# A change to a kernel

A Trainium2 kernel in Tile for eight cores. Each change is traced through the code before it is run; then its result is given, and at the end why.

## The inputs

From the reference program:

~~~python
kernel_name = 'mk_vit_tower_cls_d1_tok_img1024_r4_1d1ebd'
~~~

The reference program's inputs, by name, type and shape, before any split over the cores:

~~~text
x: bfloat16 [32, 256, 256, 1]
cls_tok: bfloat16 [1, 1, 256]
L0_tok_Wa: bfloat16 [1024, 1]
L0_tok_ba: bfloat16 [1]
L0_tok_Wd1: bfloat16 [3072, 3]
L0_tok_bd1: bfloat16 [3]
L0_tok_Wd2: bfloat16 [12288, 3]
L0_tok_bd2: bfloat16 [3]
L0_tok_Wd3: bfloat16 [49152, 3]
L0_tok_bd3: bfloat16 [3]
L0_attn_w_qkv: bfloat16 [256, 16, 192]
L0_attn_b_qkv: bfloat16 [16, 192]
L0_attn_w_out: bfloat16 [16, 64, 256]
L0_attn_b_out: bfloat16 [256]
L0_ffn_w_gate: bfloat16 [1024, 256]
L0_ffn_w_up: bfloat16 [1024, 256]
L0_ffn_w_down: bfloat16 [256, 1024]
~~~

## The kernel

This version passes the check below. Parts that the changes do not touch are left out, as marked.

~~~python
import math
import ml_dtypes
import numpy as np
import concourse.bass as bass
from concourse import mybir
from concourse.libnrt import (
    PhysicalAddress,
    get_dma_mask_from_physical,
    logical_to_physical_core_id,
)
BF = mybir.dt.bfloat16
F32 = mybir.dt.float32
F16 = mybir.dt.float16
I32 = mybir.dt.int32
A = mybir.AluOpType
F = mybir.ActivationFunctionType
X = mybir.AxisListType.X
NBF = ml_dtypes.bfloat16
EPS = 1e-5
MAGIC = 1536.0
NH, DH, S = 16, 64, 256
SCALE = 1.0 / math.sqrt(192.0)
FORCE_FALLBACK = False
WARM = 1
POOL_E = ((2, 6), (1, 3, 6))
def input_shard_spec():
    ranks = ("core_a", "core_b", "hbm")
    return {
        "x": (ranks, None, None, None),
        "L0_ffn_w_gate": (ranks, None),
        "L0_ffn_w_up": (ranks, None),
        "L0_ffn_w_down": (None, ranks),
    }
def _slopes8():
    start = 2.0 ** (-(2.0 ** (-(math.log2(NH) - 3))))
    return np.array([8.0 * start * start**i for i in range(NH)], np.float64)
def _tables():
# ... lines 38 to 48 left out
    E = np.zeros((128, NH, 384), np.float64)
# ... lines 50 to 72 left out
    D = np.where(kk <= qq, (kk - qq).astype(np.float32), np.float32(-1e30))
# ... lines 74 to 78 left out
def kernel(tc, ins, outs):
    nc = tc.nc
    out = outs[0]
    V, P, AC, T, SP = nc.vector, nc.gpsimd, nc.scalar, nc.tensor, nc.sync
# ... lines 83 to 87 left out
    with es:
        pp = es.enter_context(tc.tile_pool(name="persist", bufs=1))
        psx = ExitStack()
        ps = psx.enter_context(tc.tile_pool(name="ps", bufs=1, space=bass.MemoryType.PSUM))
        def pt_(tag, bufs, shape, dt=F32):
            return ps.tile(list(shape), dt, name="p" + tag, tag=tag, bufs=bufs)
        def big(shape=(128, 2, 512), dt=F32):
            return pt_("S", 2, shape, dt)
        def bq(shape=(128, 512), dt=F32):
            return pt_("q", 2, shape, dt)
        def po(shape, dt=F32):
            return pt_("o", 1, shape, dt)
        def sm(shape, dt=F32):
            return pt_("t", 1, shape, dt)
        idb = pp.tile([128, 128], BF, name="idb")
        idf = pp.tile([128, 128], F16, name="idf")
        idff = pp.tile([128, 128], F32, name="idff")
        blk = pp.tile([128, 128], F32, name="blk")
        lsc = pp.tile([128, 4], F32, name="lsc")
        psm = pp.tile([128, 128], BF, name="psm")
        pdf = pp.tile([128, 128], BF, name="pdf")
        sgn = pp.tile([128, 1], F32, name="sgn")
        ones = pp.tile([128, 128], F32, name="ones")
        cosT = pp.tile([128, S], BF, name="cosT")
        sinT = pp.tile([128, S], BF, name="sinT")
        W = pp.tile([128, 3, 2, 1024], BF, name="W")
        Wo = pp.tile([128, 8, 256], BF, name="Wo")
        W8 = pp.tile([128, 8, 768], BF, name="W8")
        wsh = pp.tile([128, 768], BF, name="wsh")
        sums8 = pp.tile([128, 8, 3], F32, name="sums8")
        hT = pp.tile([128, 2, 4, S], BF, name="hT")
        QR = pp.tile([128, 4, 2, 2, 1024], BF, name="QR")
        VV = pp.tile([128, 4, 2, NH, 65], BF, name="VV")
        E = pp.tile([128, NH, 384], BF, name="E")
        bvob = pp.tile([1, 256], BF, name="bvob")
        onb = pp.tile([1, 128], BF, name="onb")
        resid = pp.tile([128, 8, 256], BF, name="resid")
        bT = pp.tile([128, 3, 8], F32, name="bT")
        bTb = pp.tile([128, 8], BF, name="bTb")
        bvo = pp.tile([128, 256], F32, name="bvo")
        bob = pp.tile([128, 256], BF, name="bob")
        Kc = pp.tile([128, 8], BF, name="Kc")
        KB = pp.tile([128, 8, 16], BF, name="KB")
        vcT = pp.tile([128, 8], BF, name="vcT")
        vrow = pp.tile([1, 1024], BF, name="vrow")
        Vblk = pp.tile([128, NH, 65], BF, name="Vblk")
        mk = pp.tile([128, 8, 16], F32, name="mk")
        mh = pp.tile([16, 16], F32, name="mh")
        Ecls = pp.tile([16, S], BF, name="Ecls")
        Pc = pp.tile([128, 4, S], BF, name="Pc")
        wsc = pp.tile([128, 3], F32, name="wsc")
        wds = pp.tile([128, 3], F32, name="wds")
        rz = pp.tile([128, 4, 4, 2, 4], F32, name="rz")
        U = pp.tile([128, 36], F32, name="U")
        eps8 = pp.tile([128, 8], F32, name="eps8")
        nhalf = pp.tile([128, 8], F32, name="nhalf")
        mgc = pp.tile([128, 1], F32, name="mgc")
        clsr = pp.tile([1, 256], BF, name="clsr")
        hTc = pp.tile([128, 2], BF, name="hTc")
        hTcb = pp.tile([128, 2, 16], BF, name="hTcb")
        def dma(o, i, eng=SP):
            return eng.dma_start(out=o, in_=i)
        pw_ = es.enter_context(tc.tile_pool(name="phB", bufs=1))
        pc_ = es.enter_context(tc.tile_pool(name="phC", bufs=1))
        ar = es.enter_context(tc.tile_pool(name="area", bufs=1))
        def at_(off, shape, dt, name, bufs=1):
            return ar.tile(list(shape), dt, name=name, tag=name, bufs=bufs, offset=off)
# ... lines 155 to 157 left out
        def load_x(hf, engs):
            for b in range(2):
                dma(Xt[hf][64 * b : 64 * b + 64].rearrange("p r c -> p (r c)"), xr[2 * hf + b], engs[b])
# ... lines 161 to 164 left out
        War = pw_.tile([128, 32], BF, name="War")
        bdr = pw_.tile([128, 3, 3], BF, name="bdr")
        bar = pw_.tile([128, 1], BF, name="bar")
        brv = pw_.tile([8, 2, 64], BF, name="brv")
        brq = pw_.tile([8, 2, 128], BF, name="brq")
# ... lines 170 to 207 left out
        def load_E(n):
            dma(E[:, 4 * n : 4 * n + 4].rearrange("p h n -> p (h n)"), tab["E"][:, 1536 * n : 1536 * n + 1536])
# ... lines 210 to 223 left out
        TK = {}
        def cols(L, SD, e):
            lv = L[:].rearrange("p (t s) r c -> p t s r c", s=2)
            e.tensor_tensor(lv[:, 0], SD[:, :, :, 0::2], SD[:, :, :, 1::2], A.add)
            e.tensor_tensor(lv[:, 1], SD[:, :, :, 0::2], SD[:, :, :, 1::2], A.subtract)
        def tk_analysis(hf):
            B_ = P if hf else V
# ... lines 231 to 237 left out
            def rows(SD, src):
                B_.tensor_tensor(SD[:, 0], src[:, 0::2, :], src[:, 1::2, :], A.add)
                B_.tensor_tensor(SD[:, 1], src[:, 0::2, :], src[:, 1::2, :], A.subtract)
# ... lines 241 to 245 left out
        def tk_level3(hf):
            o0, L1, L2, L3, SD3 = TK[hf]
            p3 = bq([128, 2, 64])
            T.matmul(p3[:, 0, :], psm[:], L2[:, 0, 0, :], start=True, stop=True)
            T.matmul(p3[:, 1, :], pdf[:], L2[:, 0, 0, :], start=True, stop=True)
            AC.activation(SD3[:, :, 0, :], p3[:], F.Copy)
            cols(L3, SD3, V)
            TK[hf] = (o0, L1, L2, L3)
        def tk_logits(hf):
            o0, L1, L2, L3 = TK[hf]
            part = pw_.tile([128, 10], F32, name=f"part{hf}")
            lg = pw_.tile([128, 3, 3], F32, name=f"lg{hf}")
            if hf:
                jks = [at_(o0 + 6 * K1, [128, 768], BF, "jk1")] * 10
            else:
                big_ = at_(43 * K1, [128, 3, 768], BF, "jk0a")
                sml_ = at_(10 * K1, [128, 896], BF, "jk0b")
# ... lines 263 to 269 left out
            pl = bq([128, 10])
            T.matmul(pl[:], blk[:], part[:], start=True, stop=True)
            la = pw_.tile([128, 1], F32, name=f"la{hf}")
            V.tensor_tensor(lg[:], pl[:, 0:9].rearrange("p (a b) -> p a b", a=3), bdr[:], A.add)
            V.tensor_tensor(la[:], pl[:, 9:10], bar[:], A.add)
            mx = pw_.tile([128, 3], F32, name=f"mx{hf}")
            V.tensor_reduce(mx[:], lg[:], X, A.max)
            V.tensor_tensor(lg[:], lg[:], mx[:].unsqueeze(2).to_broadcast([128, 3, 3]), A.subtract)
            ex = pw_.tile([128, 3, 4], F32, name=f"ex{hf}")
            ea = pw_.tile([128, 1], F32, name=f"ea{hf}")
            AC.activation(ea[:], la[:], F.Exp, scale=-1.0)
            AC.activation(ex[:, :, 1:4], lg[:], F.Exp)
            sme = pw_.tile([128, 4], F32, name=f"sme{hf}")
            V.tensor_scalar(sme[:, 3:4], ea[:], 1.0, None, A.add)
            V.reduce_sum(sme[:, 0:3], ex[:, :, 1:4], axis=X)
            rs = pw_.tile([128, 4], F32, name=f"rs{hf}")
            V.reciprocal(rs[:], sme[:])
            V.tensor_tensor(rs[:], rs[:], lsc[:], A.mult)
            wt = pw_.tile([128, 3, 4], F32, name=f"wt{hf}")
# ... lines 289 to 292 left out
        def tk_synth(hf, part=None):
            o0, L1, L2, L3, wt = TK[hf]
            def synth(L, lev, R, C, dst, oSY):
                if part != 2:
                    SY = at_(o0 + oSY, [128, 2, R, 2, C], BF, f"SY{lev}{hf}")
                    av, hd = L[:, 0::2], L[:, 1::2]
                    V.tensor_tensor(SY[:, :, :, 0, :], av, hd, A.add)
                    V.tensor_tensor(SY[:, :, :, 1, :], av, hd, A.subtract)
                    SYt[lev, hf] = SY
                    if part == 1:
                        return
                SY = SYt[lev, hf]
                lo = SY[:, 0].rearrange("p r e c -> p (r e) c")
                hi = SY[:, 1].rearrange("p r e c -> p (r e) c")
                V.tensor_tensor(dst[:, :, 0::2], lo, hi, A.add)
                V.tensor_tensor(dst[:, :, 1::2], lo, hi, A.subtract)
            if part in (None, 0):
                for bi in (1, 2, 3):
                    AC.activation(L1[:, bi], L1[:, bi], F.Copy, scale=wt[:, 0, bi : bi + 1])
                V.tensor_tensor(L3[:, :, 0, :], L3[:, :, 0, :], wt[:, 2, :].unsqueeze(2).to_broadcast([128, 4, 32]), A.mult)
                SY3 = at_(o0 + 5120, [128, 2, 1, 32], BF, f"SY3{hf}")
                V.scalar_tensor_tensor(SY3[:], L3[:, 1::2], sgn[:, 0:1], L3[:, 0::2], A.mult, A.add)
                V.tensor_tensor(L2[:, 1:4, 0, :], L2[:, 1:4, 0, :], wt[:, 1, 1:4].unsqueeze(2).to_broadcast([128, 3, 64]), A.mult)
                V.tensor_tensor(L2[:, 0, :, 0::2], SY3[:, 0], SY3[:, 1], A.add)
                V.tensor_tensor(L2[:, 0, :, 1::2], SY3[:, 0], SY3[:, 1], A.subtract)
                synth(L2, 1, 1, 64, L1[:, 0], 4096)
                if part == 0:
                    return
            if part == 1:
                synth(L1, 0, 2, 128, None, 0)
                return
            rec = at_(o0 + 6 * K1, [128, 4, 256], BF, f"rec{hf}")
            synth(L1, 0, 2, 128, rec, 0)
# ... lines 326 to 330 left out
        def tk_ln(hf):
            o0, rec = TK[hf]
            st = pw_.tile([128, 4, 6], F32, name=f"st{hf}")
            mv = pw_.tile([128, 4, 2], F32, name=f"mv{hf}")
# ... lines 335 to 338 left out
            rst = pw_.tile([128, 4], F32, name=f"rst{hf}")
            AC.activation(rst[:], mv[:, :, 1], F.Ln, bias=eps8[:, 0:1])
            AC.activation(rst[:], rst[:], F.Exp, scale=-0.5)
            hln = at_(o0 + 8 * K1, [128, 4, 256], BF, f"hln{hf}")
            for r in range(4):
                V.tensor_scalar(hln[:, r, :], rec[:, r, :], mv[:, r, 0:1], rst[:, r : r + 1], A.subtract, A.mult)
            return hln
        def tk_lnt(hf, hln):
            pt = bq([128, 2, 4, 128], BF)
            for f in range(2):
                for r in range(4):
                    T.transpose(pt[:, f, r, :], hln[:, r, 128 * f : 128 * f + 128], idb[:])
            for f in range(2):
                o_ = hT[:, f, 2 * hf : 2 * hf + 2].rearrange("p b (g r) -> p b g r", r=4)
                i_ = pt[:, f].rearrange("p r (b g) -> p b g r", b=2)
                if f == 0:
                    V.tensor_copy(o_, i_)
                else:
                    AC.activation(o_, i_, F.Copy)
        def bias_t():
            for t in range(3):
                pt = sm([128, 8], BF)
                T.transpose(pt[:], brq[:, t] if t < 2 else brv[:].rearrange("p e f -> p (e f)"), idb[0:8, 0:8])
                AC.activation(bT[:, t, :], pt[:], F.Copy)
            AC.activation(bTb[:], bT[:, 2, :], F.Copy)
        def w_perm(t):
            for k in range(2):
                for e in range(2):
                    o_ = W[:, t, k, :].rearrange("p (g e h d) -> p g e h d", g=4, e=2, h=4)[:, :, e]
                    i_ = Wraw[:, t, k, :].rearrange("p (g h e d) -> p g h e d", g=4, h=4, e=2)[:, :, :, e]
                    if t:
                        P.tensor_copy(o_, i_)
                    else:
                        AC.activation(o_, i_, F.Copy)
        def cls1():
            bvw = at_(10 * K1, [128, 8, 128], BF, "bvw")
            P.tensor_copy(bvw[:], bTb[:].unsqueeze(2).to_broadcast([128, 8, 128]))
            pb = po([128, 256])
            for j in range(8):
                T.matmul(pb[:], bvw[:, j, :], Wo[:, j, :], start=(j == 0), stop=(j == 7))
            V.tensor_tensor(bvo[:], pb[:], bob[:], A.add)
            V.tensor_copy(bvob[:], bvo[0:1, :])
        def resid_bias(i):
            P.tensor_tensor(resid[:, i, :], resid[:, i, :], bvo[:], A.add)
        def cls0():
            stc = pw_.tile([1, 6], F32, name="stc")
            mvc = pw_.tile([1, 2], F32, name="mvc")
            V.bn_stats(stc[:], clsr[:])
            V.bn_aggr(mvc[:], stc[:])
            rsc = pw_.tile([1, 1], F32, name="rsc")
            AC.activation(rsc[:], mvc[:, 1:2], F.Ln, bias=eps8[0:1, 0:1])
            AC.activation(rsc[:], rsc[:], F.Exp, scale=-0.5)
            hc = pw_.tile([1, 256], BF, name="hc")
            V.tensor_scalar(hc[:], clsr[:], mvc[:, 0:1], rsc[:, 0:1], A.subtract, A.mult)
# ... lines 393 to 397 left out
        def cls2():
            pk = po([128, 2, 8])
            for t in range(2):
                for j in range(8):
                    c0 = 128 * j if t else 128 * (2 * (j % 4) + j // 4)
                    for k in range(2):
                        T.matmul(pk[:, t, j : j + 1], W[:, t + 1, k, c0 : c0 + 128], hTc[:, k : k + 1], start=(k == 0), stop=(k == 1))
            V.tensor_tensor(Kc[:], pk[:, 0, :], bT[:, 1, :], A.add)
            V.tensor_tensor(vcT[:], pk[:, 1, :], bT[:, 2, :], A.add)
            V.tensor_tensor(KB[:], mk[:], Kc[:].unsqueeze(2).to_broadcast([128, 8, 16]), A.mult)
        def cls3():
            for n in range(2):
                pv = po([16, 512])
                for k in range(2):
                    T.matmul(pv[:], hTcb[:, k, :], W[:, 2, k, 512 * n : 512 * n + 512], start=(k == 0), stop=(k == 1))
                AC.activation(vrow[:, 512 * n : 512 * n + 512], pv[0:1, :], F.Copy)
                V.tensor_tensor(Vblk[0:16, 8 * n : 8 * n + 8, 0:64], pv[:].rearrange("p (h d) -> p h d", h=8), mh[:, 8 * n : 8 * n + 8].unsqueeze(2).to_broadcast([16, 8, 64]), A.mult)
            V.tensor_copy(Vblk[0:16, :, 64], mh[:])
        def wt_sums(cw):
            wab = pw_.tile([128, 3], F32, name="wab")
            mys = pw_.tile([128, 3], F32, name="mys")
            wj = at_(22 * K1, [128, 256], BF, "wj")
            for i in range(3):
                AC.activation(wj[:], wsh[:, 256 * i : 256 * i + 256], F.Abs, accum_out=wab[:, i : i + 1])
            pw2 = po([128, 3])
            T.matmul(pw2[:], ones[:], wab[:], start=True, stop=True)
            V.tensor_copy(mys[:], pw2[:])
            cw.remote_dma_broadcast_einops(sums8[:], mys[:], remote_sem=cw.sems[0], repeat="R p f -> S p R f")
            cw.wait_inc(cw.sems[0], 16, acquire=[sums8[:]])
        def wt_quant(cw):
            wmn = pw_.tile([128, 3], F32, name="wmn")
# ... lines 429 to 432 left out
            q16 = pw_.tile([128, 6, 128], F16, name="q16")
            for i in range(3):
                V.tensor_scalar(q16[:, 2 * i : 2 * i + 2, :].rearrange("p a b -> p (a b)"), wsh[:, 256 * i : 256 * i + 256], wsc[:, i : i + 1], MAGIC, A.mult, A.add)
            V.tensor_scalar(q16[:], q16[:], MAGIC + 1.0, MAGIC - 1.0, A.min, A.max)
            pt = po([128, 6, 128], F16)
            for i in range(6):
                T.transpose(pt[:, i, :], q16[:, i, :], idf[:])
            AC.activation(wsh[:].rearrange("p (a b) -> p a b", a=6), pt[:], F.Copy, bias=-MAGIC)
            cw.remote_dma_broadcast_einops(W8[:], wsh[:], remote_sem=cw.sems[1], repeat="R p f -> S p R f")
            cw.wait_inc(cw.sems[1], 16, acquire=[W8[:]])
        cosb = cosT[:].unsqueeze(1).to_broadcast([128, 8, S])
        sinb = sinT[:].unsqueeze(1).to_broadcast([128, 4, S])
        def qk(g, hb):
            qb = at_(37 * K1, [128, 2, 2, 512], BF, "qb", 3)
            for t in range(2):
                pq2 = big() if hb == 0 else None
                for e in range(2):
                    pq = pq2[:, e, :] if hb == 0 else bq()[:]
                    for k in range(2):
                        T.matmul(pq, W[:, t, k, 128 * (2 * g + e) : 128 * (2 * g + e) + 128],
                                 hT[:, k, 2 * hb : 2 * hb + 2, :].rearrange("p b t -> p (b t)"), start=(k == 0), stop=(k == 1))
                    AC.activation(qb[:, e, t, :], pq, F.Identity, bias=bT[:, t, 4 * e + g : 4 * e + g + 1])
            t2 = at_(12 * K1, [128, 2, 2, 512], BF, "t2a", 2) if hb == 0 else at_(49 * K1, [128, 2, 2, 512], BF, "t2b", 2)
            v4 = lambda a_: a_.rearrange("p t (b n) -> p (t b) n", b=2)
            for e in range(2):
                V.tensor_tensor(v4(t2[:, e]), v4(qb[:, 1 - e]), sinb, A.mult)
# ... lines 459 to 461 left out
            V.tensor_tensor(QR[:, g, 0, :, c], qb[:, 0], t2[:, 0], A.subtract)
            (V if g == 3 else P).tensor_tensor(QR[:, g, 1, :, c], qb[:, 1], t2[:, 1], A.add)
        def vproj(b, qt):
            for n in range(2):
                pv = bq()
                for k in range(2):
                    T.matmul(pv[:], hT[:, k, b, 128 * qt : 128 * qt + 128], W[:, 2, k, 512 * n : 512 * n + 512], start=(k == 0), stop=(k == 1))
                AC.activation(VV[:, b, qt, 8 * n : 8 * n + 8, 0:64], pv[:].rearrange("p (h d) -> p h d", h=8), F.Copy)
        def clskey(b):
            pc = sm([16, S])
            for j in range(8):
                T.matmul(pc[:], KB[:, j, :], QR[:, j % 4, j // 4, 0, S * b : S * b + S], start=(j == 0), stop=(j == 7))
            ec = pw_.tile([16, S], BF, name="ec", bufs=2)
            AC.activation(ec[:], pc[:], F.Exp, scale=SCALE, accum_out=U[0:16, 32 + b : 33 + b])
            V.tensor_tensor(Pc[0:16, b, :], ec[:], Ecls[:], A.mult)
        PT = {}
        AT = {}
        def attnT():
            if 0 not in AT:
                AT[0] = at_(20 * K1, [128, 4, 8, S], BF, "attnT")
            return AT[0]
        def scores(b, g):
            pS = [big(), big()]
            for kb in range(2):
                for e in range(2):
                    for hh in range(4):
                        rows = slice(32 * hh, 32 * hh + 32)
                        T.matmul(pS[hh // 2][:, hh % 2, 256 * kb : 384 if kb else 256], QR[rows, g, e, 1, S * b + 128 * kb : S * b + 128 * kb + 128],
                                 QR[rows, g, e, 0, S * b + 128 * kb : S * b + 256], start=(e == 0), stop=(e == 1))
            for pr in range(2):
                j = 2 * g + pr
                prb = at_(58 * K1, [128, 2, 384], BF, "pt", 4)
                AC.activation(prb[:], pS[pr][:, :, 0:384], F.Exp, scale=SCALE, accum_out=U[:, 8 * b + j : 8 * b + j + 1])
                (P if j in POOL_E[b // 2] else V).tensor_tensor(prb[:], prb[:], E[:, 2 * j : 2 * j + 2, :], A.mult)
                PT[b, j] = prb
        def keep_busy(bank, n):
            for _ in range(n):
                T.matmul(bank[:], idb[:], W[:, 2, 0, 0:512], start=True, stop=True)
        def av(b, g):
            pT = sm([128, 2, S], BF)
            for qt in range(2):
                bank = (bq if qt or b > 1 else po)([128, 512])
                keep_busy(bank, 1 if b > 1 or (b, g) == (0, 0) else 0)
                pO = bank[:, 0:260].rearrange("p (h d) -> p h d", h=4)
                T.matmul(bank[:, 0:260], Pc[:, b, 128 * qt : 128 * qt + 128], Vblk[:, 4 * g : 4 * g + 4, :].rearrange("p h d -> p (h d)"), start=True, stop=False, skip_group_check=True)
                for hh in range(4):
                    h = 4 * g + hh
                    prb = PT[b, h // 2]
                    if qt == 0:
                        T.matmul(pO[:, hh, :], prb[:, hh % 2, 0:128], VV[:, b, 0, h, :], start=False, stop=True, skip_group_check=True)
                    else:
                        T.matmul(pO[:, hh, :], prb[:, hh % 2, 128:256], VV[:, b, 0, h, :], start=False, stop=False, skip_group_check=True)
                        T.matmul(pO[:, hh, :], prb[:, hh % 2, 256:384], VV[:, b, 1, h, :], start=False, stop=True, skip_group_check=True)
                V.reciprocal(rz[:, b, g, qt, :], pO[:, :, 64])
                at = pw_.tile([128, 4, 64], BF, name="at", bufs=3)
                V.tensor_tensor(at[:], pO[:, :, 0:64], rz[:, b, g, qt, :].unsqueeze(2).to_broadcast([128, 4, 64]), A.mult)
                for e in range(2):
                    T.transpose(pT[:, e, 128 * qt : 128 * qt + 128], at[:, 2 * e : 2 * e + 2, :].rearrange("p a d -> p (a d)"), idb[:])
            if g % 2:
                V.tensor_copy(attnT()[:, b, 2 * g : 2 * g + 2, :], pT[:])
            else:
                AC.activation(attnT()[:, b, 2 * g : 2 * g + 2, :], pT[:], F.Copy)
        def attn_ops(bs):
            seq = [(b, g) for b in bs for g in range(4)]
            ops = []
            for i, (b, g) in enumerate(seq):
                if g == 0:
                    ops.append(lambda b=b: clskey(b))
                ops.append(lambda b=b, g=g: scores(b, g))
                if i:
                    ops.append(lambda q=seq[i - 1]: av(*q))
            ops.append(lambda q=seq[-1]: av(*q))
            return ops
        def merge(main, other):
            done = 0
            for i, f in enumerate(main):
                f()
                want = (i + 1) * len(other) // len(main)
                while done < want:
                    other[done]()
                    done += 1
        FT = {}
        def ftiles():
            if 0 not in FT:
                FT[0] = (at_(50 * K1, [128, 8, 256], F32, "H1"), at_(16 * K1, [128, 8, 2, 128], BF, "XT"), pc_.tile([128, 8, 12], F32, name="FS"))
            return FT[0]
        XQ = {}
        def f1a(i, lhs, pO, key=None, pool=False):
            H1, XT, FS = ftiles()
            at1 = lambda t_: t_[:, bass.ds(i, 1)].rearrange("p o n -> p (o n)")
            for j in range(8):
                T.matmul(pO[:], lhs(j), Wo[:, j, :], start=(j == 0), stop=(j == 7))
            h1, s = at1(H1), (lambda a, b: FS[:, bass.ds(i, 1), a:b].rearrange("p o n -> p (o n)"))
            V.tensor_tensor(h1, pO[:], at1(resid), A.add)
            st = pc_.tile([128, 6], F32, name="fst", bufs=2)
            mv = pc_.tile([128, 2], F32, name="fmv", bufs=2)
            V.bn_stats(st[:], h1)
            V.bn_aggr(mv[:], st[:])
            rst = pc_.tile([128, 1], F32, name="frst", bufs=2)
            if pool:
                P.tensor_tensor(rst[:], mv[:, 1:2], eps8[:, 0:1], A.add)
                P.tensor_tensor(rst[:], rst[:], nhalf[:, 0:1], A.pow)
            else:
                AC.activation(rst[:], mv[:, 1:2], F.Ln, bias=eps8[:, 0:1])
                AC.activation(rst[:], rst[:], F.Exp, scale=-0.5)
            c = pc_.tile([128, 256], F32, name="fc", bufs=2)
            V.tensor_scalar(c[:], h1, mv[:, 0:1], None, A.subtract)
            V.tensor_reduce(s(0, 1), c[:], X, A.max, apply_absolute_value=True)
            V.tensor_scalar(s(1, 2), s(0, 1), rst[:, 0:1], 1e-5, A.mult, A.max)
            sc = pc_.tile([128, 2], F32, name="fsc", bufs=2)
            V.reciprocal(sc[:, 0:1], s(1, 2))
            V.tensor_scalar(sc[:, 1:2], sc[:, 0:1], 127.0, rst[:, 0:1], A.mult, A.mult)
            xq = pc_.tile([128, 256], F16, name="fxq", bufs=4)
            AC.activation(xq[:], c[:], F.Identity, scale=sc[:, 1:2], bias=mgc[:, 0:1])
            XQ[key] = xq
        def f1b(i, px, key=None):
            H1, XT, FS = ftiles()
            for f in range(2):
                T.transpose(px[:, f, :], XQ[key][:, 128 * f : 128 * f + 128], idf[:])
            AC.activation(XT[:, bass.ds(i, 1)].rearrange("p o f n -> p (o f) n"), px[:], F.Copy, bias=-MAGIC)
        def lhs_of(i):
            return lambda j: attnT()[:, i // 2, j, 128 * (i % 2) : 128 * (i % 2) + 128]
        gm = pw_.tile([128, 3], F32, name="gm")
        def gcheck(i):
            lo, hi = ((0, 96), (96, 128))[i]
            rzf = rz[:].rearrange("p a b c d -> p (a b c d)")[:, lo:hi]
            g1 = pw_.tile([128, hi - lo], F32, name=f"g1{i}")
            g2 = pw_.tile([128, hi - lo], F32, name=f"g2{i}")
            V.tensor_scalar(g1[:], rzf, 1e-30, None, A.is_ge)
            V.scalar_tensor_tensor(g2[:], rzf, 1e11, g1[:], A.is_le, A.mult, accum_out=gm[:, i : i + 1])
        def ucheck():
            g3 = pw_.tile([128, 36], F32, name="g3")
            V.tensor_scalar(g3[:], U[:], -1.0 if FORCE_FALLBACK else 1e17, 1.0, A.is_le, A.mult)
            V.reduce_sum(gm[:, 2:3], g3[:], axis=X)
        def guard():
# ... lines 597 to 599 left out
            gi = pw_.tile([1, 1], I32, name="gi", bufs=2)
# ... lines 601 to 603 left out
            with tc.If(okv < full):
# ... lines 605 to 608 left out
                with tc.For_i(0, 4, 1) as b:
                    with tc.For_i(0, 4, 1) as g:
# ... lines 611 to 617 left out
                        with tc.For_i(0, 2, 1) as qt:
                            pT = sm([128, 2, 128], BF)
                            at = at_(39 * K1, [128, 4, 64], BF, "fat")
                            for hh in range(4):
                                q_ = stg[:, hh, 0, bass.ds(128 * qt, 128)]
                                pS = bq([128, 257])
                                T.matmul(pS[:, 1:257], q_, stg[:, hh, 1, :], start=True, stop=True)
                                T.matmul(pS[:, 0:1], q_, kcs[:, hh : hh + 1], start=True, stop=True)
                                am = at_(40 * K1, [128, 257], F32, "fam")
                                V.tensor_scalar(am[:], Dt[:, bass.ds(qt, 1), :].rearrange("p o n -> p (o n)"), slp[:, bass.ds(4 * g + hh, 1)], None, A.mult)
                                V.scalar_tensor_tensor(am[:], pS[:], SCALE, am[:], A.mult, A.add)
                                nm = pw_.tile([128, 1], F32, name="fnm", bufs=1)
                                V.tensor_reduce(nm[:], am[:], X, A.max, negate=True)
                                fp = at_(42 * K1, [128, 257], BF, "ffp")
                                fz = pw_.tile([128, 1], F32, name="ffz", bufs=1)
                                AC.activation(fp[:], am[:], F.Exp, bias=nm[:, 0:1], accum_out=fz[:])
                                V.reciprocal(fz[:], fz[:])
                                fT = at_(43 * K1, [128, 3, 128], BF, "ffT")
# ... lines 636 to 640 left out
                                V.tensor_copy(fT[0:1, 2, :], pp_[0:1, 2, :])
                                pO = po([128, 64])
                                for kb in range(2):
                                    v_ = VV[:, bass.ds(b, 1), kb, bass.ds(4 * g + hh, 1), 0:64].rearrange("p x y d -> p (x y d)")
                                    T.matmul(pO[:], fT[:, kb, :], v_, start=(kb == 0), stop=False)
                                T.matmul(pO[:], fT[0:1, 2, :], vrow[0:1, bass.ds(256 * g + 64 * hh, 64)], start=False, stop=True)
                                V.tensor_scalar(at[:, hh, :], pO[:], fz[:, 0:1], None, A.mult)
                            for pr in range(2):
                                T.transpose(pT[:, pr, :], at[:, 2 * pr : 2 * pr + 2, :].rearrange("p a d -> p (a d)"), idb[:])
                            V.tensor_copy(attnT()[:, bass.ds(b, 1), bass.ds(2 * g, 2), bass.ds(128 * qt, 128)].rearrange("p x j n -> p (x j) n"), pT[:])
                with tc.For_i(0, 3, 1) as b:
                    with tc.For_i(0, 2, 1) as qt:
                        i = nc.snap(2 * b + qt) if hasattr(nc, "snap") else 2 * b + qt
                        f1a(i, lambda j: attnT()[:, bass.ds(b, 1), j, bass.ds(128 * qt, 128)].rearrange("p o n -> p (o n)"), po([128, 256]))
                        f1b(i, po([128, 2, 128], F16))
                f2mm(0, None)
        G = nc.dram_tensor("gath", [8, 8, 128, 256], BF, kind="Internal")
        YT = {}
        def Y():
            if 0 not in YT:
                YT[0] = at_(37 * K1, [128, 8, 256], BF, "Y")
            return YT[0]
        ycls = pc_.tile([1, 256], BF, name="ycls")
        ST = {}
        def pf(tag, bufs, shape, dt=F32):
            return psf[0].tile(list(shape), dt, name="p" + tag, tag=tag, bufs=bufs)
        MM = {}
        def f2mm(i, pair, parts=(0, 1)):
            XT = ftiles()[1]
            for u in parts:
                if (i, u) not in MM:
                    MM[i, u] = pair(u)[:].rearrange("p a b -> p (a b)")
                for m in range(2):
                    for k in range(2):
                        T.matmul(MM[i, u][:, 512 * m : 512 * m + 512], XT[:, i, k, :], W8[:, 4 * m : 4 * m + 4, 256 * u + 128 * k : 256 * u + 128 * k + 128], start=(k == 0), stop=(k == 1))
        GS = {}
        def f2g(i):
            s = ftiles()[2][:, i]
            V.tensor_scalar(s[:, 4:6], wds[:, 0:2], s[:, 1:2], None, A.mult)
            if i:
                f2mm(i, lambda u: pf("fg", 1, [128, 2, 512]), (0,))
            GS[i] = at_(0, [128, 1024], BF, "fg", 2)
            AC.activation(GS[i][:], MM[i, 0], F.Silu, scale=s[:, 4:5])
        def f2u(i):
            H1, XT, FS = ftiles()
            s, g = FS[:, i], GS[i]
            if i:
                f2mm(i, lambda u: pf("fu", 1, [128, 2, 512]), (1,))
            pu = MM[i, 1]
            hr = at_(4 * K1, [128, 1024], BF, "fhr", 2)
            V.tensor_tensor_reduce(hr[:], pu, g[:], 1.0, 0.0, A.mult, A.max, s[:, 6:7])
            V.tensor_scalar(g[:], hr[:], 1.0, None, A.mult, A.min, accum_out=s[:, 9:10])
            V.scalar_tensor_tensor(s[:, 6:7], s[:, 9:10], -1.0, s[:, 6:7], A.mult, A.max)
            V.tensor_scalar(s[:, 7:8], s[:, 6:7], s[:, 5:6], 1e-5, A.mult, A.max)
            V.reciprocal(s[:, 8:9], s[:, 7:8])
            V.tensor_scalar(s[:, 10:11], s[:, 8:9], 127.0, s[:, 5:6], A.mult, A.mult)
            hq = at_(8 * K1, [128, 1024], F16, "fhq", 2)
            if i == 7:
                V.tensor_scalar(hq[:, 0:512], hr[:, 0:512], s[:, 10:11], MAGIC, A.mult, A.add)
                AC.activation(hq[:, 512:1024], hr[:, 512:1024], F.Identity, scale=s[:, 10:11], bias=mgc[:, 0:1])
            elif i % 2:
                P.tensor_scalar(hq[:], hr[:], s[:, 10:11], MAGIC, A.mult, A.add)
            else:
                AC.activation(hq[:], hr[:], F.Identity, scale=s[:, 10:11], bias=mgc[:, 0:1])
            V.tensor_scalar(s[:, 11:12], s[:, 7:8], wds[:, 2:3], None, A.mult)
            ST[i] = hq
        def f3(i):
            H1, XT, FS = ftiles()
            hq = ST[i]
            hqT = at_(12 * K1, [128, 8, 128], BF, "hqT", 2)
            if i < 7:
                ph = pf("fh", 2, [128, 8, 128], F16)
                for it in range(8):
                    T.transpose(ph[:, it, :], hq[:, 128 * it : 128 * it + 128], idf[:])
                AC.activation(hqT[:], ph[:], F.Copy, bias=-MAGIC)
            else:
                for u in range(2):
                    ph = pf("fh", 2, [128, 4, 128], F16)
                    for it in range(4):
                        T.transpose(ph[:, it, :], hq[:, 512 * u + 128 * it : 512 * u + 128 * it + 128], idf[:])
                    if u:
                        AC.activation(hqT[:, 4:8], ph[:], F.Copy, bias=-MAGIC)
                    else:
                        V.tensor_scalar(hqT[:, 0:4], ph[:], MAGIC, None, A.subtract)
            pd = pf("fd", 1, [128, 256])
            for it in range(8):
                T.matmul(pd[:], hqT[:, it, :], W8[:, it, 512:768], start=(it == 0), stop=(it == 7))
            V.scalar_tensor_tensor(Y()[:, i, :], pd[:], FS[:, i, 11:12], H1[:, i, :], A.mult, A.add)
        CL = {}
        def fcl1():
            pO = po([1, 256])
            for j in range(8):
                T.matmul(pO[:], vcT[:, j : j + 1], Wo[:, j, :], start=(j == 0), stop=False)
            T.matmul(pO[:], onb[0:1, 0:1], bvob[:], start=False, stop=True)
            h1 = pc_.tile([1, 256], F32, name="ch1")
            V.tensor_tensor(h1[:], pO[:], clsr[:], A.add)
            st = pc_.tile([1, 6], F32, name="cst")
            mv = pc_.tile([1, 2], F32, name="cmv")
            V.bn_stats(st[:], h1[:])
            V.bn_aggr(mv[:], st[:])
            rst = pc_.tile([1, 1], F32, name="crst")
            AC.activation(rst[:], mv[:, 1:2], F.Ln, bias=eps8[0:1, 0:1])
            AC.activation(rst[:], rst[:], F.Exp, scale=-0.5)
            c = pc_.tile([1, 256], F32, name="cc")
            V.tensor_scalar(c[:], h1[:], mv[:, 0:1], rst[:, 0:1], A.subtract, A.mult)
            s = pc_.tile([1, 4], F32, name="cs")
            V.tensor_reduce(s[:, 0:1], c[:], X, A.max, apply_absolute_value=True)
            V.tensor_scalar(s[:, 1:2], s[:, 0:1], 1e-5, None, A.max)
            V.reciprocal(s[:, 2:3], s[:, 1:2])
            V.tensor_scalar(s[:, 3:4], s[:, 2:3], 127.0, None, A.mult)
            xq = pc_.tile([1, 256], F16, name="cxq")
            V.tensor_scalar(xq[:], c[:], s[:, 3:4], MAGIC, A.mult, A.add)
            CL.update(h1=h1, s=s, xq=xq)
        def fcl2():
            h1, s, xq = CL["h1"], CL["s"], CL["xq"]
            px = po([128, 2, 2], F16)
            for f in range(2):
                T.transpose(px[:, f, 0:1], xq[:, 128 * f : 128 * f + 128], idf[0:1, 0:1])
            xT = pc_.tile([128, 2, 1], BF, name="cxT")
            V.tensor_scalar(xT[:], px[:, :, 0:1], MAGIC, None, A.subtract)
            pb_ = po([128, 1])
            T.matmul(pb_[:], ones[0:1, :], s[:, 1:2], start=True, stop=True)
            sB = pc_.tile([128, 8], F32, name="csB")
            V.tensor_copy(sB[:, 0:1], pb_[:])
            V.tensor_scalar(sB[:, 1:3], wds[:, 0:2], sB[:, 0:1], None, A.mult)
            CL.update(xT=xT, sB=sB)
        def fcl3():
# ... lines 768 to 773 left out
            g = pc_.tile([128, 8], F32, name="cg")
            e = pc_.tile([128, 8], F32, name="ce")
            gu = pc_.tile([128, 2, 8], F32, name="cgu")
            for t in range(2):
                V.tensor_scalar(gu[:, t, :], pgu[:, t, :], sB[:, 1 + t : 2 + t], None, A.mult)
            AC.activation(e[:], gu[:, 0, :], F.Exp, scale=-1.0)
            V.tensor_scalar(e[:], e[:], 1.0, None, A.add)
            V.reciprocal(e[:], e[:])
            V.tensor_tensor(g[:], gu[:, 0, :], e[:], A.mult)
            hr = pc_.tile([128, 8], F32, name="chr")
            V.tensor_tensor(hr[:], gu[:, 1, :], g[:], A.mult)
            am = pc_.tile([128, 1], F32, name="cam")
            V.tensor_reduce(am[:], hr[:], X, A.max, apply_absolute_value=True)
            CL.update(hr=hr, am=am)
        def fcl4():
            sB, hr, am = CL["sB"], CL["hr"], CL["am"]
            pa_ = po([1, 128])
            T.transpose(pa_[:], am[:], idff[:])
            m1 = pc_.tile([1, 4], F32, name="cm1")
            V.tensor_reduce(m1[:, 0:1], pa_[:], X, A.max)
            V.tensor_scalar(m1[:, 1:2], m1[:, 0:1], 1e-5, None, A.max)
            pb2 = po([128, 1])
            T.matmul(pb2[:], ones[0:1, :], m1[:, 1:2], start=True, stop=True)
            V.tensor_copy(sB[:, 3:4], pb2[:])
            V.reciprocal(sB[:, 4:5], sB[:, 3:4])
            V.tensor_scalar(sB[:, 5:6], sB[:, 4:5], 127.0, None, A.mult)
            V.tensor_scalar(sB[:, 6:7], sB[:, 3:4], wds[:, 2:3], None, A.mult)
            hq = pc_.tile([128, 8], F16, name="chq")
            V.tensor_scalar(hq[:], hr[:], sB[:, 5:6], MAGIC, A.mult, A.add)
            hqb = pc_.tile([128, 8], BF, name="chqb")
            V.tensor_scalar(hqb[:], hq[:], MAGIC, None, A.subtract)
            CL.update(hqb=hqb)
        def fcl5():
            pd = po([1, 256])
            for it in range(8):
                T.matmul(pd[:], CL["hqb"][:, it : it + 1], W8[:, it, 512:768], start=(it == 0), stop=(it == 7))
            V.scalar_tensor_tensor(ycls[:], pd[:], CL["sB"][0:1, 6:7], CL["h1"][:], A.mult, A.add)
            dma(out[:, 0:1, :].rearrange("b o c -> o b c"), ycls[:].unsqueeze(1).to_broadcast([1, 32, 256]))
        def arms():
            for arm in tc.SwitchCoreId([mybir.EngineType.Pool, mybir.EngineType.SP], n=128):
                lg_ = arm.logical
                r = lg_ % 8
                root = logical_to_physical_core_id(lg_ - r, 0)
                yield r, lg_, root
        def send(cc, i):
            b, t = i // 2, i % 2
            dma(out[b, 1 + 128 * t : 129 + 128 * t, :], Y()[:, i, :], AC if i > 6 else SP)
            for r, lg_, root in arms():
                if r:
                    me = logical_to_physical_core_id(lg_, 0)
                    pad = PhysicalAddress.from_phys(root)
                    cc.remote_dma(G[i, r], Y()[:, i, :], remote_sem=cc.sems[i], pid=pad.pnc, routing_id=pad.rid,
                                  dma_engine_mask=get_dma_mask_from_physical(me, root))
                elif i == 0:
                    cc.wait_entry_barrier(synchronizes=[G[:]])
        def recv(cc, tiles):
            for r, lg_, root in arms():
                if r == 0:
                    tot = sum(bin(get_dma_mask_from_physical(logical_to_physical_core_id(lg_ + q, 0), root)).count("1") for q in range(1, 8))
                    for i in tiles:
                        b, t = i // 2, i % 2
                        cc.wait_inc(cc.sems[i], tot, acquire=[G[i]])
                        dma(out[4 + b :: 4, 1 + 128 * t : 129 + 128 * t, :].rearrange("q p c -> p q c"), G[i, 1:].rearrange("q p c -> p q c"))
        tk_analysis(0)
# ... lines 838 to 846 left out
        tk_level3(1)
        tk_logits(1)
        load_E(0)
        cwx = ExitStack()
        cw = cwx.enter_context(tc.collective(replica_groups=[list(range(8))], shared_outs=[sums8[:], W8[:]], sems=2))
        wt_sums(cw)
        oth = [cls2, cls3, lambda: vproj(0, 0), lambda: load_E(1), lambda: vproj(0, 1), cls1]
        merge([lambda g=g: qk(g, 0) for g in range(4)], oth)
        load_E(2)
        load_E(3)
        ops = attn_ops((0, 1, 2, 3))
        A_ = lambda i: lambda: f1a(i, lhs_of(i), po([128, 256]), i)
        B_ = lambda i: lambda: f1b(i, po([128, 2, 128], F16), i)
        Q_ = lambda g: lambda: qk(g, 1)
        V_ = lambda b, qt: lambda: vproj(b, qt)
        R_ = lambda i: lambda: resid_bias(i)
        after = {
            1: [lambda: tk_synth(1, 0)], 3: [V_(1, 0), lambda: tk_synth(1, 1)], 5: [V_(1, 1), lambda: tk_synth(1, 2)], 6: [lambda: HL.append(tk_ln(1))], 7: [lambda: tk_lnt(1, HL[0])],
            8: [Q_(0)], 9: [lambda: wt_quant(cw)], 10: [Q_(1), R_(0), R_(1)], 12: [Q_(2), R_(2), R_(3)], 14: [Q_(3), A_(0), V_(2, 0), R_(4)], 15: [V_(2, 1), R_(5), A_(1)],
            16: [V_(3, 0), R_(6), cwx.close], 17: [V_(3, 1), R_(7), B_(0)], 18: [fcl1], 19: [B_(1)], 20: [A_(2)], 21: [A_(3)], 22: [fcl2], 23: [B_(2)],
            24: [B_(3)], 25: [fcl3], 29: [fcl4, A_(4)], 30: [A_(5)], 31: [fcl5], 32: [B_(4)], 33: [B_(5)], 34: [lambda: gcheck(0), ucheck, lambda: f2mm(0, lambda u: big(), (0,))],
        }
        HL = []
        for n, f in enumerate(ops):
            f()
            for h in after.get(n, ()):
                h()
        f2mm(0, lambda u: big(), (1,))
        gcheck(1)
        guard()
        f2g(0)
        psx.close()
        psf = [es.enter_context(tc.tile_pool(name="psf", bufs=1, space=bass.MemoryType.PSUM, reuse_waits="tile"))]
        with tc.collective(replica_groups=[list(range(8))], shared_outs=[G[:]], sems=8) as cc:
            fo = lambda: pf("fo", 1, [128, 256])
            fx = lambda: pf("fo", 1, [128, 2, 128], F16)
            for i in range(8):
                if i < 7:
                    f2g(i + 1)
                f2u(i)
                if 1 < i < 4:
                    f1a(4 + i, lhs_of(4 + i), fo(), i, True)
                if 2 < i < 5:
                    f1b(3 + i, fx(), i - 1)
                if i:
                    f3(i - 1)
                    send(cc, i - 1)
                if i == 4:
                    recv(cc, (0, 1, 2))
                if i > 4:
                    recv(cc, (i - 2,))
            f3(7)
            send(cc, 7)
            recv(cc, (6, 7))
~~~

## The check

Each version is built for the chip and then run in the instruction-level simulator with its race detector on. The run must end, and the outputs must be finite and agree with the reference within bounds. A version can fail by a data race, a semaphore race, a deadlock, NaN or inf, wrong values, a read of memory that it has not written, or a refusal by the build. The simulator fills memory that was never written with NaN and refuses most reads of bytes that still belong to an earlier tile. Tile gives a tile its slot at its first write; tiles of one tag take their slots in the order in which the code first writes them, while other ready work may be reordered; a deadlock over slots is found when the kernel is built. The race detector takes semaphore waits and drains, with what follows from them, as order. Queue order serves between TensorE's matmuls and transposes, except in the row-tile case below; on another engine it does not order a compute instruction's write after an earlier compute instruction's read, whatever the distance. It also counts as data races, when nothing orders them, two engines on one PSUM bank and 32-partition quadrant, reads included; two matmuls from different row tiles of one tiling mode into one bank and quadrant; and two Pool instructions in which different Q7 cores both read or both write the same 16 partitions, the cores being counted from each operand's start partition. A wait on an engine's compute instruction covers its earlier compute instructions. Most reads of SBUF or PSUM bytes last written under another tensor's name are refused, padding included.

## Change 1, to the kernel above

~~~diff
--- before.py
+++ after.py
@@ -546,11 +546,15 @@
                 FT[0] = (at_(50 * K1, [128, 8, 256], F32, "H1"), at_(16 * K1, [128, 8, 2, 128], BF, "XT"), pc_.tile([128, 8, 12], F32, name="FS"))
             return FT[0]
         XQ = {}
+        def f1mm(lhs, pO):
+            for j in range(8):
+                T.matmul(pO[:], lhs(j), Wo[:, j, :], start=(j == 0), stop=(j == 7))
+            return pO
         def f1a(i, lhs, pO, key=None, pool=False):
+            f1r(i, f1mm(lhs, pO), key, pool)
+        def f1r(i, pO, key=None, pool=False):
             H1, XT, FS = ftiles()
             at1 = lambda t_: t_[:, bass.ds(i, 1)].rearrange("p o n -> p (o n)")
-            for j in range(8):
-                T.matmul(pO[:], lhs(j), Wo[:, j, :], start=(j == 0), stop=(j == 7))
             h1, s = at1(H1), (lambda a, b: FS[:, bass.ds(i, 1), a:b].rearrange("p o n -> p (o n)"))
             V.tensor_tensor(h1, pO[:], at1(resid), A.add)
             st = pc_.tile([128, 6], F32, name="fst", bufs=2)
@@ -682,11 +686,10 @@
             GS[i] = at_(0, [128, 1024], BF, "fg", 2)
             AC.activation(GS[i][:], MM[i, 0], F.Silu, scale=s[:, 4:5])
         def f2u(i):
+            f2mm(i, lambda u: pf("fu", 1, [128, 2, 512]), (1,))
+        def f2e(i):
             H1, XT, FS = ftiles()
-            s, g = FS[:, i], GS[i]
-            if i:
-                f2mm(i, lambda u: pf("fu", 1, [128, 2, 512]), (1,))
-            pu = MM[i, 1]
+            s, g, pu = FS[:, i], GS[i], MM[i, 1]
             hr = at_(4 * K1, [128, 1024], BF, "fhr", 2)
             V.tensor_tensor_reduce(hr[:], pu, g[:], 1.0, 0.0, A.mult, A.max, s[:, 6:7])
             V.tensor_scalar(g[:], hr[:], 1.0, None, A.mult, A.min, accum_out=s[:, 9:10])
@@ -695,16 +698,12 @@
             V.reciprocal(s[:, 8:9], s[:, 7:8])
             V.tensor_scalar(s[:, 10:11], s[:, 8:9], 127.0, s[:, 5:6], A.mult, A.mult)
             hq = at_(8 * K1, [128, 1024], F16, "fhq", 2)
-            if i == 7:
-                V.tensor_scalar(hq[:, 0:512], hr[:, 0:512], s[:, 10:11], MAGIC, A.mult, A.add)
-                AC.activation(hq[:, 512:1024], hr[:, 512:1024], F.Identity, scale=s[:, 10:11], bias=mgc[:, 0:1])
-            elif i % 2:
-                P.tensor_scalar(hq[:], hr[:], s[:, 10:11], MAGIC, A.mult, A.add)
-            else:
-                AC.activation(hq[:], hr[:], F.Identity, scale=s[:, 10:11], bias=mgc[:, 0:1])
+            V.tensor_scalar(hq[:, 0:512], hr[:, 0:512], s[:, 10:11], MAGIC, A.mult, A.add)
+            AC.activation(hq[:, 512:1024], hr[:, 512:1024], F.Identity, scale=s[:, 10:11], bias=mgc[:, 0:1])
             V.tensor_scalar(s[:, 11:12], s[:, 7:8], wds[:, 2:3], None, A.mult)
             ST[i] = hq
-        def f3(i):
+        HT = {}
+        def f3t(i):
             H1, XT, FS = ftiles()
             hq = ST[i]
             hqT = at_(12 * K1, [128, 8, 128], BF, "hqT", 2)
@@ -722,6 +721,10 @@
                         AC.activation(hqT[:, 4:8], ph[:], F.Copy, bias=-MAGIC)
                     else:
                         V.tensor_scalar(hqT[:, 0:4], ph[:], MAGIC, None, A.subtract)
+            HT[i] = hqT
+        def f3d(i):
+            H1, XT, FS = ftiles()
+            hqT = HT[i]
             pd = pf("fd", 1, [128, 256])
             for it in range(8):
                 T.matmul(pd[:], hqT[:, it, :], W8[:, it, 512:768], start=(it == 0), stop=(it == 7))
@@ -874,27 +877,38 @@
         f2mm(0, lambda u: big(), (1,))
         gcheck(1)
         guard()
-        f2g(0)
         psx.close()
         psf = [es.enter_context(tc.tile_pool(name="psf", bufs=1, space=bass.MemoryType.PSUM, reuse_waits="tile"))]
+        fo = lambda: pf("fo", 1, [128, 256])
+        fx = lambda: pf("fo", 1, [128, 2, 128], F16)
+        ET = mybir.EngineType
         with tc.collective(replica_groups=[list(range(8))], shared_outs=[G[:]], sems=8) as cc:
-            fo = lambda: pf("fo", 1, [128, 256])
-            fx = lambda: pf("fo", 1, [128, 2, 128], F16)
-            for i in range(8):
-                if i < 7:
-                    f2g(i + 1)
-                f2u(i)
-                if 1 < i < 4:
-                    f1a(4 + i, lhs_of(4 + i), fo(), i, True)
-                if 2 < i < 5:
-                    f1b(3 + i, fx(), i - 1)
-                if i:
-                    f3(i - 1)
+            with tc.manual_schedule(engines={ET.PE, ET.Activation, ET.DVE}):
+                pO = f1mm(lhs_of(6), fo())
+                f2g(0)
+                f2g(1)
+                f1r(6, pO, 0, True)
+                f2u(1)
+                f2e(0)
+                pO = f1mm(lhs_of(7), fo())
+                for i in range(1, 8):
+                    if i > 1:
+                        f2u(i)
+                    f3t(i - 1)
+                    if i < 7:
+                        f2g(i + 1)
+                    if i == 1:
+                        f1r(7, pO, 1, True)
+                    f2e(i)
+                    if i < 3:
+                        f1b(5 + i, fx(), i - 1)
+                    f3d(i - 1)
                     send(cc, i - 1)
-                if i == 4:
-                    recv(cc, (0, 1, 2))
-                if i > 4:
-                    recv(cc, (i - 2,))
-            f3(7)
-            send(cc, 7)
-            recv(cc, (6, 7))
+                    if i == 4:
+                        recv(cc, (0, 1, 2))
+                    if i > 4:
+                        recv(cc, (i - 2,))
+                f3t(7)
+                f3d(7)
+                send(cc, 7)
+                recv(cc, (6, 7))
~~~

### Trace

1. The hunks, in order.
   - `f1a` is split into `f1mm` (eight matmuls into `pO`) and `f1r` (everything after them); `f1a` now calls both.
   - The up-projection matmul stays in `f2u` (PSUM tag `fu`), and the rest moves to `f2e`. For every `i`, `hq` is now written half by DVE and half by ScalarE; the Pool variant is gone.
   - `f3` is split into `f3t` (tag `fh`, tile `hqT`, dict `HT`) and `f3d` (tag `fd`, `Y`).
   - In the tail, `f2g(0)` moves behind `psx.close()`, and PE, Activation and DVE run under `tc.manual_schedule`. Tiles 6 and 7 are done earlier, with keys 0 and 1.

2. Names and arguments of the split. `f1a` calls `f1r(i, f1mm(lhs, pO), key, pool)`. `f1mm` is evaluated first and returns the same `pO`. `f1r` is bound later in the same scope but before any call. The call inside `guard` passes no key, so `XQ[None]` is set and read by `f1b(i, ...)` with its default key, which matches. The only shift is that `ftiles()` is reached after the matmuls instead of before. A slot is given at first write, so nothing moves.

3. Keys and indices of tiles 6 and 7. `f1r(6, pO, 0, True)` sets `XQ[0]`; the loop at i=1 calls `f1b(6, fx(), 0)`. `f1r(7, pO, 1, True)` runs at i=1 and sets `XQ[1]`; at i=2 `f1b(7, fx(), 1)` reads it. The old `XQ[0]` and `XQ[1]` were consumed by `B_(0)` and `B_(1)` at ops 17 and 19. The first read of `XT[:, 6]` is in `f2g(6)` at i=5, and of `XT[:, 7]` in `f2g(7)` at i=6. `FS[:, 6]` comes from `f1r(6)` and is read at i=5. All writers precede their readers in the code. The fallback loop rebuilds tiles 0 to 5 only, and `f1mm(lhs_of(6))` still follows `guard()`, so it sees the rebuilt `attnT`.

4. PSUM space. The tags are `fo` 1 bank, `fg` 2 (4 KiB), `fu` 2, `fh` 2×1, `fd` 1: eight banks, as available. The order of first use changes from fg, fu, fh, fd, fo to fo, fg, fu, fh, fd.

5. Reads after `psx.close()`. `f2g(0)` reads `MM[0, 0]`, a `big()` tile of the closed pool, and `f2e(0)` reads `MM[0, 1]`. Could a new tile take those banks before the reads? The new pool has `reuse_waits="tile"`, and a tile's release depends on all of its accessors; releases are generated after tracing. So a reader that is traced after the first `fu` write, as `f2e(0)` is here, still holds the bank. The result is a wait, and the remaining question is whether that wait closes a cycle.

6. The cycle test for the start of the tail.
   - PE order: `f1mm(6)` into fo, `f2g(1)` into fg, `f2u(1)` into fu, `f1mm(7)` into fo.
   - DVE order: scales of `f2g(0)` and `f2g(1)`, `f1r(6)`, `f2e(0)`.
   - ScalarE order: Silu 0, Silu 1, `xq` of tile 6, the `hq` half of tile 0.
   - If fu sits on `MM[0, 1]`, `f2u(1)` waits for the `tensor_tensor_reduce` of `f2e(0)`. That needs Silu 0 and `f1r(6)`, which need only `f1mm(6)`, earlier on PE. No cycle.
   - If fg sits on `MM[0, 1]`, the same DVE chain releases it. `f1r(6)` on DVE waits for Pool's `rst`, not for ScalarE, so Silu 1 is not in the chain.
   - If fg sits on `MM[0, 0]`, Silu 0 releases it, the first instruction of its queue.
   - If fo sat on `MM[0, 1]`, then `f1mm(6)` would wait for `f2e(0)`, which stands behind `f1r(6)`, which waits for `f1mm(6)`: a cycle.

7. Does fo sit there? The old pool has `S` 4 banks, `q` 2, `o` 1, `t` 1. In the printed code `q` (`tk_level3(1)`) and `o` (`wt_sums`) are used before `S` (`qk`), and `bias_t`, which uses `t`, must precede the use of `bT` in `qk`. If tags are placed by first use, `S` comes last, in banks 4-7, and the new fo comes first, in bank 0, over `q`. Then fg covers 1-2, fu 3-4, fh 5-6, fd 7; only fu, fh and fd meet `S`. fh and fd are first written at i=1, after `f2e(0)`. The placement rule and the left-out lines of `tk_analysis` and `cls0` are not shown, so this stays the residual risk; on the printed order there is no cycle.

8. The single `fo` slot. The sequence is tile-6 sum, tile-7 sum, `fx` of 6, `fx` of 7. The first is released by `V.tensor_tensor(h1, pO[:], ...)` of `f1r(6)`, ahead of `f2e(0)`; `f1mm(7)` waits for that. The second is released by `f1r(7)` at i=1, before `f1b(6)` in the same trip. The third is released by the ScalarE copy in `f1b(6)`, before i=2. Each releaser stands ahead of the next writer.

9. A middle trip, i=3.
   - PE: `f2u(3)` needs fu from `f2e(2)`, trip 2. `f3t(2)` transposes need both halves of `hq(2)`, trip 2. `f2g(4)` needs fg from Silu 3, issued in trip 2. `f3d(2)` needs `hqT(2)`, which ScalarE copies in this trip before Silu 4.
   - DVE: `f2e(3)` needs fu(3) and `GS[3]` (trip 2); then Y of tile 2.
   - ScalarE: `hqT(2)`, Silu 4, `hq(3)` second half.
   - `GS` has two slots: `GS[4]` takes the slot of `GS[2]`, last touched in `f2e(2)`. `fhr` and `fhq` take slots freed by `f2e(1)` and `f3t(1)`. None looks forward.

10. First and last trips. At i=1 `f2u` is skipped, having run before the loop; `f2g(2)` needs `GS[0]`, freed by `f2e(0)`. At i=7 no `f2g` follows. `f3t(7)` allocates two `fh` tiles in two slots, the slot of `f3t(5)` and that of `f3t(6)`, both released by ScalarE copies. Its split halves match the halves of `hq`.

11. `hq` arithmetic. Both halves are the forms used before for i=7: F16 output with scale `s[:, 10:11]` and `MAGIC`. DVE and ScalarE operands are SBUF, the halves are disjoint, and `f3t` reads after both. Dropping Pool removes no explicit wait; Tile makes all semaphores.

12. Communication. `send(cc, i - 1)` runs at i=1..7 for tiles 0..6, then 7. `recv` gets (0,1,2), 3, 4, 5, then (6,7). Semaphore indices, totals and `wait_entry_barrier` at tile 0 are unchanged, and the arms use Pool and SP, outside the manual set. The `AC` store of tile 7 follows `f3d(7)`.

13. Weighing. Values, keys and slots hold, and each fixed queue order has its releaser ahead of its waiter. The riskiest access is `f2e(0)` reading `MM[0, 1]` after `f2u(1)` has asked for a bank; the tile-wise `reuse_waits` and the DVE order of step 6 close it. The possible fault would be a slot deadlock if fo overlapped that tile. The forecast is a pass.

Verdict before the run: it passes the check (chance of passing: 74 in 100).

### Result

The version deadlocked.

~~~text
concourse.bass_interp.DeadlockException: Deadlock detected!
Core 0, ins I-2303, BassTilePoolBoundary (release boundary of pool ps) from kernel.py::880 deadlocked waiting for instruction I-2354, InstCustomDveAnt from kernel.py::694 to complete in instruction I-2303
Core 0, ins I-2303, BassTilePoolBoundary (release boundary of pool ps) from kernel.py::880 deadlocked waiting for instruction I-4341, BassTileRelease from test.py::544 to start in instruction I-2303
Core 0, ins I-2304, BassTilePoolBoundary (alloc boundary of pool psf) from kernel.py::881 deadlocked waiting for instruction I-2303, BassTilePoolBoundary (release boundary of pool ps) from kernel.py::880 to start in instruction I-2304
Core 0, ins I-2312, InstMatmult from kernel.py::551 deadlocked waiting for instruction I-2304, BassTilePoolBoundary (alloc boundary of pool psf) from kernel.py::881 to complete in instruction I-2312
Core 0, ins I-2313, InstMatmult from kernel.py::551 deadlocked waiting for instruction I-2304, BassTilePoolBoundary (alloc boundary of pool psf) from kernel.py::881 to complete in instruction I-2313
Core 0, ins I-2313, InstMatmult from kernel.py::551 deadlocked waiting for instruction I-2312, InstMatmult from kernel.py::551 to start in instruction I-2313
Core 0, ins I-2314, InstMatmult from kernel.py::551 deadlocked waiting for instruction I-2313, InstMatmult from kernel.py::551 to start in instruction I-2314
Core 0, ins I-2315, InstMatmult from kernel.py::551 deadlocked waiting for instruction I-23
~~~

## Trying a fix

The printed part of the cut message closes with the fixed DVE order. The release boundary of `ps`, I-2303 at line 880 (`psx.close()`), waits for I-2354 at line 694, the `tensor_tensor_reduce` of `f2e(0)`, which reads `MM[0, 1]`. The alloc boundary of `psf`, I-2304, waits for I-2303, and I-2312, the first matmul of `f1mm(lhs_of(6), fo())`, for I-2304. Under `manual_schedule` the DVE reaches `f2e(0)` only after `f1r(6, pO, 0, True)`, whose first add needs those matmuls. That order, set by the change, shuts the ring. Step 6 saw this shape, but made it depend on bank overlap. A repair has to let both readers of `ps`, `f2g(0)` and `f2e(0)`, run before anything that waits for `psf`. Placing both ahead of `psx.close()` leaves the boundary nothing later in the code to wait for.

~~~diff
--- before.py
+++ after.py
@@ -878,4 +878,6 @@
         gcheck(1)
         guard()
+        f2g(0)
+        f2e(0)
         psx.close()
         psf = [es.enter_context(tc.tile_pool(name="psf", bufs=1, space=bass.MemoryType.PSUM, reuse_waits="tile"))]
@@ -886,9 +888,7 @@
             with tc.manual_schedule(engines={ET.PE, ET.Activation, ET.DVE}):
                 pO = f1mm(lhs_of(6), fo())
-                f2g(0)
                 f2g(1)
                 f1r(6, pO, 0, True)
                 f2u(1)
-                f2e(0)
                 pO = f1mm(lhs_of(7), fo())
                 for i in range(1, 8):
~~~

`f2e(0)` needs only `MM[0, 1]`, `GS[0]` and `FS`, all produced before the close, so both boundaries can complete before `f1mm(6)`. Tags keep their order of first writes, and the PSUM total stays at eight banks. The later fo, fg, fu, fh and fd releases still stand ahead of their next writers in each fixed queue. What remains is a fault the early deadlock hid, such as the core switches inside `manual_schedule` or a race on a reused bank; a pass is likelier. Chance of passing: 80 in 100.

The patched version passed the check.

The run confirms that the deadlock is gone and no second fault shows; it was not run on a chip. The patch cures the fault for the check. It gives up the fixed order of `f2g(0)` and `f2e(0)`. With `f2e(0)` ahead of the close, `f2g(0)` had to move too, because `f2e(0)` reads `GS[0]`, which `f2g(0)` sets. The forecast's "needs only `MM[0, 1]`, `GS[0]` and `FS`" is false: `f2e(0)` also reads `wds[:, 2:3]` and `mgc[:, 0:1]`, also written before the close.

## Why change 1 failed

The deciding rule comes from the message: the first write to a tile of `psf` waits for the alloc boundary, that boundary waits for the release boundary of `ps`, and the release boundary waits for the outstanding read I-2354 of an old tile and for a tile release. The wait is named between pools, not between the banks of two tiles. The printed message is cut before the ring closes; the last link, `f2e(0)` behind `f1r(6)` on DVE, is read from the code.

Before change 1 a read of `ps` also stood behind the close, in `f2u(0)`. DVE was not held to written order there, and tile 6's `f1a` followed `f2u(0)` in the code, so nothing that this read needed came from `psf`.

On a chip. The build stops while the instructions are being ordered, so no program exists and nothing reaches a chip.

The trace in hindsight. Step 5 went wrong: "The result is a wait" was right, but the wait was taken to belong to one tile and its bank, on the strength of the words `reuse_waits="tile"`, whose effect was never checked.

Step 6 then wrote down the very cycle, but only "If fo sat on `MM[0, 1]`", and step 7 dismissed it with a bank placement guessed from order of first use. Step 6's other cases rest on the same per-bank reading, and "which need only `f1mm(6)`" stops one link short: `f1mm(6)` itself writes the new pool. Step 13 repeats the error.

The printed code held the warning: two reads of `ps` tiles stand behind `psx.close()`, Silu 0, moved there by the change, and the `tensor_tensor_reduce` of tile 0. In the new fixed DVE order `f1r(6)`, which consumes a `psf` tile, stands before the second. The patched version puts both reads ahead of the close.

To carry over. When reads of an old PSUM pool's tiles stand behind its close, check that no such read depends on anything written in the new pool, whatever banks the tiles take. Follow its data, and on an engine whose order is fixed also every instruction ahead of it.
